# A change to a kernel

A Trainium2 kernel in raw Bass. Each change is traced through the code before it is run; then its result is given, and at the end why.

## The inputs

From the reference program:

~~~python
kernel_name = 'mk_cond_seq_d4_seqx_r4_bf9d7d'
~~~

The reference program's inputs, by name, type and shape:

~~~text
x: float32 [4, 512, 288]
cond_1152: float32 [4, 288]
L0_cond_w_adaln: float32 [288, 1728]
L0_cond_b_adaln: float32 [1728]
L0_cond_w_qkv: float32 [288, 864]
L0_cond_b_qkv: float32 [864]
L0_cond_w_proj: float32 [288, 288]
L0_cond_b_proj: float32 [288]
L0_cond_w_gate: float32 [288, 4]
L0_cond_w1: float32 [4, 288, 1152]
L0_cond_b1: float32 [4, 1152]
L0_cond_w2: float32 [4, 1152, 288]
L0_cond_b2: float32 [4, 288]
L1_cond_qkv_w: float32 [288, 864]
L1_cond_qkv_b: float32 [864]
L1_cond_out_w: float32 [288, 288]
L1_cond_out_b: float32 [288]
L1_cond_w1: float32 [288, 1152]
L1_cond_b1: float32 [1152]
L1_cond_w2: float32 [1152, 288]
L1_cond_b2: float32 [288]
L1_cond_ada_w: float32 [288, 1728]
L1_cond_ada_b: float32 [1728]
L2_cond_W_qkv: float32 [288, 864]
L2_cond_b_qkv: float32 [864]
L2_cond_W_proj: float32 [288, 288]
L2_cond_b_proj: float32 [288]
L2_cond_W_fc1: float32 [288, 1152]
L2_cond_b_fc1: float32 [1152]
L2_cond_W_fc2: float32 [1152, 288]
L2_cond_b_fc2: float32 [288]
L2_cond_W_ada: float32 [288, 1728]
L2_cond_b_ada: float32 [1728]
L3_cond_P: float32 [288, 64]
L3_cond_W: float32 [2016, 288]
L3_cond_b: float32 [2016]
~~~

## The kernel

This version passes the check below. Parts that the changes do not touch are left out, as marked.

~~~python
import concourse.bass as bass
from concourse import mybir
from contextlib import ExitStack
F32 = mybir.dt.float32
F32R = mybir.dt.float32r
BF16 = mybir.dt.bfloat16
I32 = mybir.dt.int32
ALU = mybir.AluOpType
ACT = mybir.ActivationFunctionType
AX = mybir.AxisListType
ADD = bass.bass_isa.ReduceOp.add
B, N, C = 4, 512, 288
TOK = B * N
HEADS, HD = 16, 18
HID = 4 * C
EXPERTS = 4
LAYERS = 3
P = 128
TT = N // P
NT = TOK // P
KC = C // P
TAIL = C - KC * P
T3 = 3 * TAIL
TB = T3 + 2
HG = HEADS // 4
QM = C // 96
HM = HID // P
STK = 6 * HD
PART_RUNS = [(0, 0, 3), (3, 1, 2), (5, 2, 1)]
XNW = KC * P + T3
SETS = [(0, e) for e in range(EXPERTS)] + [(1, 0), (2, 0)]
UNITS = B * HM
LN_EPS = 1e-6
SCALE = float(HD) ** -0.5
D3 = 64
SKEW = D3 * (D3 - 1) // 2
VP = 126
VT_ = SKEW // VP
TAYLOR = 11
SQUARINGS = 16
QR_OPS = 24
QR_CUTS = (22, 53)
TINY = 1e-37
CHUNK_BANK = (2, 3, 2)
QK_BANK = (0, 1, 7)
V_SET, EXPM_SET, U_SET = 1, 2, 5
EXPM_UNIT, U_UNIT = 15, UNITS - HM
PARTS = 5
O_STEPS = 11
NEXT_UNIT = (25, 27, 32)
TAIL_STEPS = {(2, 2): 0, (2, 5): 1, (3, 0): 2, (3, 2): 3, (3, 4): 4, (3, 6): 5}
P_UNIT = 31
W1_UNIT = 8 - O_STEPS
FIRST = len(TAIL_STEPS) - O_STEPS
def build(nc, x, cond, layers, l3_P, l3_W, l3_b, out):
    ctx = ExitStack()
    with ctx:
        BASE = (nc.sbuf_base + 31) // 32 * 32
        top = [BASE]
        def at(name, shape, dt, offset):
            return nc.alloc_sbuf_tensor_at(name, shape, dt, offset=offset)
        def new(name, shape, dt):
            size = 2 if dt == BF16 else 4
            for n in shape[1:]:
                size *= n
            t = at(name, shape, dt, top[0])
            top[0] += (size + 31) // 32 * 32
            return t
        def region(size):
            top[0] += size
            return top[0] - size
        XR = new("residual", [P, NT, C], F32)
        xo = region(2 * KC * TOK * 4)
        XS = at("x_split", [P, B, 2, KC, N], F32R, xo)
        OT = at("o_t", [P, B * HG, N], F32, xo)
        XT = new("x_tail", [TB, TOK], F32R)
# ... lines 77 to 79 left out
        XN = [at("x_norm0", [P, TT, XNW], F32, ra), at("x_norm1", [P, TT, XNW], F32, ra + 9728)]
        OH_ = at("o_hi", [P, KC, N], F32R, ra + 5632)
        FX = at("x_mod", [P, KC + 1, N], F32, ra + 16384)
        OL = at("o_lo", [P, KC, N], F32R, ra + 22528)
        OX = at("o_tail", [TB, N], F32R, ra + 26624)
        QR = at("qk_r", [96, 3, N], F32, ra + 22528)
        HF = at("hid_f", [P, 2, N], F32, ra + 28672)
        L3W = at("l3_w", [VP, VT_, C], F32, ra)
        SCB = at("silu_c_all", [P, B, C], F32, ra + 18432)
# ... lines 89 to 91 left out
        AS = at("skew_pm", [D3, 2, B, D3], F32, UT0 + 2048)
        NRM = at("skew_norm", [D3, 16], F32, UT0 + 4096)
        NBC = at("norm_rows", [B, 4 + D3], F32, UT0 + 4160)
        MK = at("sq_mask", [D3, 2, B, SQUARINGS], F32, UT0 + 4448)
        MKH = at("sq_half", [D3, B, SQUARINGS], F32, UT0 + 4960)
        THR = at("sq_thr", [D3, SQUARINGS], F32, UT0 + 5216)
        NW = at("wy", [D3, 8, D3], F32, UT0)
        VTR = at("v_t", [D3, C], F32, UT0 + 2048)
        ET = at("e_t", [D3, C], F32, UT0 + 3200)
        GG = at("u_rot", [P, KC + 1, B * D3], F32, UT0 + 4352)
        rb = region(59392)
        PE_ = at("probs", [P, TT, 4, N], F32, rb)
        VST = at("v_stage", [P, HG, TT, 4, 32], F32, rb + 32768)
        V = at("v", [P, NT, C], F32, rb + 40960)
        WQH = at("wqkv_hi", [P, KC, 3 * C], F32R, rb)
        WQL = at("wqkv_lo", [P, KC, 3 * C], F32R, rb + 6912)
        WQT = at("wqkv_tail", [TB, 3 * C], F32R, rb + 13824)
        PT = at("qk_parts", [96, PARTS, 3, N], BF16, rb + 17408)
# ... lines 110 to 114 left out
        TA = at("attn_branch", [P, 2, C], F32, rb + 56064)
        HH = at("hid_hi", [P, 3, N], F32R, rb + 43776)
        HL = at("hid_lo", [P, 3, N], F32R, rb + 49920)
        RAWA = new("raw_a", [P, 3 * HID], F32)
        RAWB = new("raw_b", [P, HM * C], F32)
        ADA0 = at("ada0", [P, 3, 3 * C], F32, rb + 17408)
        ADA = [RAWA[:, 0:9 * C].rearrange("p (k n) -> p k n", k=3), RAWB[:, :].rearrange("p (k n) -> p k n", k=3)]
        RAWQ = RAWA[:, 0:9 * C].rearrange("p (k n) -> p k n", k=3)
        RAW1 = RAWA[:, :].rearrange("p (k n) -> p k n", k=3)
        RAWP = RAWB[:, 0:3 * C].rearrange("p (k n) -> p k n", k=3)
        RAW2 = RAWB[:, :].rearrange("p (k n) -> p k n", k=HM)
        WPH = new("wproj_hi", [P, KC, C], F32R)
        WPL = new("wproj_lo", [P, KC, C], F32R)
        WPT = new("wproj_tail", [TB, C], F32R)
        GMSA = new("gate_msa", [P, B, C], F32)
        GMLP = new("gate_mlp", [P, B, C], F32)
        B2B = new("b2_rows", [P, 2, C], F32)
        T1 = new("branch", [P, TT, C], F32)
        GROW = at("gate_rows", [B, 2, C], F32, top[0] - TT * C * 4)
        MODC = new("mod_cols", [P, LAYERS, 4, KC + 1, B], F32)
        MV = new("ln_stats", [P, NT, 2], F32)
        BN6 = new("bn6", [P, TT, 6], F32)
        RST = new("rstd", [P, NT], F32)
        RC = new("recip", [P, HEADS], F32)
        MX = new("row_max", [P, 2, 16], F32)
        MXT = new("row_max_t", [16, 2, P], BF16)
        ONE = new("ones_bf", [16, HG, P], BF16)
        SC = new("silu_c", [97, 3, B], F32)
        SCT = new("silu_tmp", [96, 2, 3 * B], F32)
        IDN = new("ident", [P, P], F32)
        WGR = new("wgate_raw", [P, KC + 1, EXPERTS], F32)
        WGH = new("wgate_hi", [P, KC, EXPERTS], F32R)
        WGL = new("wgate_lo", [P, KC, EXPERTS], F32R)
        WGT = new("wgate_tail", [T3, EXPERTS], F32R)
        LG = new("logits", [P, NT, EXPERTS], F32)
        RK = new("rank", [P, NT, EXPERTS], F32)
        CMP = new("compare", [P, NT], F32)
        CMP2 = new("compare_pairs", [P, 2, TT, EXPERTS, EXPERTS], F32)
        LOWER = new("lower_index", [P, EXPERTS, EXPERTS], F32)
        CW = new("expert_w", [P, NT, EXPERTS], F32)
        QA = new("qr_a", [96, 3, D3], F32)
        QV = new("qr_v", [96, 3, D3], F32)
        QG = new("qr_rows_ge", [96, 3, D3], F32)
        QO = new("qr_onehot", [96, D3], F32)
        QM1 = new("qr_m", [96, 3, D3], F32)
        MHALF = new("minus_half", [P, TT], F32)
        QI = new("qr_in", [96, 2, D3], F32)
        QS = new("qr_sums", [96, 2, D3], F32)
        QC = new("qr_cols", [96, 24], F32)
        QW = new("qr_w", [96, D3], F32)
        UO = new("skew_upper", [D3, B, D3], F32)
        RR = new("rot", [D3, 2, B, D3], F32)
        VC = new("skew_col", [VP, B, VT_], F32)
        BL = new("skew_bias", [VP, VT_], F32)
        SU = new("strict_upper", [D3, D3], F32)
        UTT = new("u_t", [D3, C], F32)
        ZT = at("z_t", [D3, N], F32, ra + 22528)
        assert top[0] <= nc.sbuf_usable_end, (top[0], nc.sbuf_usable_end)
        psum = ctx.enter_context(nc.psum_tensor("psum", [P, 8, 512], F32))
        def bk(i):
            return psum[:, i, :]
        QKD = [nc.dram_tensor(f"qk_parts_d{l}", [2, 3, B, C, N], BF16, kind="Internal").ap() for l in range(LAYERS)]
        ONED = nc.dram_tensor("ones_d", [HG, 16, P], BF16, kind="Internal").ap()
        GD = [nc.dram_tensor(f"gates_d{l}", [2, B, C], F32, kind="Internal").ap() for l in range(LAYERS)]
        VD = nc.dram_tensor("skew_d", [B, SKEW], F32, kind="Internal").ap()
        SCD = nc.dram_tensor("silu_d", [B, C], F32, kind="Internal").ap()
        def sem(name):
            return ctx.enter_context(nc.semaphore(name))
# ... lines 183 to 225 left out
        s_ot = sem("o_t_copied")
        s_to = sem("o_turned")
        s_on = sem("o_normalised")
        s_pj = sem("proj_products")
        s_dvp = sem("proj_copied")
        s_xa = sem("attention_added")
        s_ms = sem("row_moments_made")
        s_rs = sem("rstd_made")
        s_xr = sem("ffn_added")
        s_wl2 = sem("wgate_split")
        s_lg = sem("gate_logits")
        s_lc = sem("gate_logits_copied")
        s_cw = sem("expert_logits_shifted")
        s_ce = sem("expert_exp")
# ... lines 240 to 251 left out
        s_p = sem("p_loaded")
        s_qr = sem("qr_steps")
        s_pace = sem("qr_pace")
        s_pp = sem("l3_products")
# ... lines 256 to 258 left out
        s_zp = sem("last_z_products")
        s_zc = sem("last_z_copied")
        s_zo = sem("last_products")
        s_fin = sem("last_added")
        s_out = sem("stored")
        LOAD = 16 * 2 * len(PART_RUNS)
        QR_END = 9 + D3 * QR_OPS
        def tn(l, s, b):
            return 12 * l + (b if s == 0 else 3 + s + 2 * b)
        def add_unit(u):
            return 6 if u < UNITS - HM else 2
        NORMS = [(0, 0, b) for b in range(B)] + [(0, 2, b) for b in range(B)] + [(1, 0, b) for b in range(B)]
        for l in range(1, LAYERS):
            due = [(HM * b + 6 - O_STEPS, (l, 2, b)) for b in range(B)]
            if l + 1 < LAYERS:
                due += [(HM * (b + 1) + add_unit(HM * (b + 1)), (l + 1, 0, b)) for b in range(B - 1)] + [(UNITS, (l + 1, 0, B - 1))]
            NORMS += [norm for _, norm in sorted(due)]
        def steps_beside(j):
            late = {1: 0, 2: 1}
            res = []
            for b in range(B):
                for k in range(O_STEPS):
                    at_ = HM * b - O_STEPS + k
                    if b == 1:
                        at_ = late.get(k, at_)
                    if at_ == j:
                        res.append((b, k))
            return res
        def first_set(l):
            return 0 if l == 0 else EXPERTS + l - 1
        def sets_of(l):
            return [f for f, (a, _) in enumerate(SETS) if a == l]
        def steps_of(l):
            return UNITS * len(sets_of(l))
        def split_pieces(l, j):
            f, u = first_set(l) + j // UNITS, j % UNITS
            pieces, more = [], f != sets_of(l)[-1]
            if more and u >= UNITS - HM:
                pieces.append(("1", f + 1, u - (UNITS - HM)))
            if more and u >= UNITS - HM + 3:
                pieces.append(("2", f + 1, u - (UNITS - HM + 3)))
            if f != first_set(l) and u < 3:
                pieces.append(("2", f, HM - 3 + u))
            return pieces
# ... lines 303 to 311 left out
        def split_done(kind, f, m):
            return split_no[(kind, f, m) if (kind, f, m) in split_no else (kind, f)] + 1
        def loads(order):
            total, res = 0, {}
            for key, n in order:
                total += 16 * n
                res[key] = total
            return res
# ... lines 320 to 329 left out
        RA, RB = loads(order_a), loads(order_b)
        def split_terms(H, L, T, XHi, XLo, XTa, wc, xc, tail):
            terms = []
            for c in range(KC):
                terms += [(H[:, c, wc], XHi[:, c, xc]), (L[:, c, wc], XHi[:, c, xc]), (H[:, c, wc], XLo[:, c, xc])]
            return terms + [(T[0:tail, wc], XTa[0:tail, xc])]
        def ada(l):
            return [ADA0, ADA[1]] if l == 0 else ADA
        def gate_rows(l, g):
            return (slice(0, B), 4 if l == 0 else 7 - g, slice(192 * g, 192 * g + C))
        QKV_CHUNKS = [(RAWQ[:, c, :], WQH[:, c, :]) for c in range(KC)] + [(RAWQ[0:TB, KC, :], WQT[:, :])]
        def qkv_cols(w, i, by_channel):
            cols = w[:, C * i:C * (i + 1)]
            if i == 2:
                return cols
            if by_channel:
                return cols.rearrange("p (g d h) -> p g d h", g=HG, h=4)
            return cols.rearrange("p (g h d) -> p g d h", g=HG, d=HD)
        block = ctx.enter_context(nc.Block())
        @block.sync
        def _(sp):
            x_v = x.rearrange("b (t p) c -> b p t c", p=P)
            def load_k288(dst, w, bias, s):
                sp.dma_start(dst[:, 0:KC, :], w[0:KC * P, :].rearrange("(k p) n -> p k n", p=P)).then_inc(s, 16)
                for r in range(3):
                    sp.dma_start(dst[r * TAIL:(r + 1) * TAIL, KC, :], w[KC * P:C, :]).then_inc(s, 16)
                for r in range(2):
                    sp.dma_start(dst[T3 + r:T3 + r + 1, KC, :], bias.unsqueeze(0)).then_inc(s, 16)
            def load_ada(l, h):
                cols, s = slice(3 * C * h, 3 * C * (h + 1)), (s_ra, s_rb)[h]
                dst = ada(l)[h]
                sp.dma_start(dst[0:96, :, :], layers[l]["ada_w"][:, cols].rearrange("(k p) n -> p k n", p=96)).then_inc(s, 16)
                sp.dma_start(dst[96:97, 0, :], layers[l]["ada_b"][cols].unsqueeze(0)).then_inc(s, 16)
            def ffn_weights(f):
                l, e = SETS[f]
                w = layers[l]
                if l == 0:
                    return w["w1"][e], w["b1"][e], w["w2"][e], w["b2"][e]
                return w["w1"], w["b1"], w["w2"], w["b2"]
            def load_w1(f):
                w1, b1, _, _ = ffn_weights(f)
                load_k288(RAW1, w1, b1, s_ra)
            def load_w2(f):
                _, _, w2, b2 = ffn_weights(f)
                sp.dma_start(RAW2, w2.rearrange("(k p) n -> p k n", p=P)).then_inc(s_rb, 16)
                sp.dma_start(B2B[:, f % 2, :], b2.partition_broadcast(P)).then_inc(s_b2[f % 2], 16)
            def store_gates(l):
                sp.wait_ge(s_gr, 2 * (l + 1))
                sp.dma_start(GD[l].rearrange("g b c -> b g c"), GROW[:, :, :]).then_inc(s_gd, 16)
            def load_gate(l, g):
                sp.wait_ge(s_gd, 16 * (l + 1))
                sp.dma_start((GMSA, GMLP)[g][:, :, :], GD[l][g].partition_broadcast(P)).then_inc((s_gm, s_gl)[g], 16)
# ... lines 382 to 403 left out
            for l in range(LAYERS):
# ... lines 405 to 407 left out
                def load_stacks(bb, g):
                    for j, q, count in PART_RUNS:
                        place = slice(HD * j, HD * (j + count))
                        rows = [QKD[l][w, :, bass.ds(bb, 1), 4 * HD * g:4 * HD * (g + 1), :].rearrange("a o (d h) t -> a (o d) (h t)", h=4) for w in range(2)]
                        sp.dma_start(Q6[place, g, :, :].rearrange("p h t -> p (h t)"), rows[0][q:q + 1].to_broadcast([count, HD, 4 * N])).then_inc(s_ld[g], 16)
                        sp.dma_start(K6[place, g, :, :].rearrange("p h t -> p (h t)"), rows[1][0:count]).then_inc(s_ld[g], 16)
                def parts_stored(b):
                    tiles = 2 * QM * (B * l + b + 1)
                    for i in range(PARTS):
                        sp.wait_ge(s_pd[i], 16 * ((tiles - i + PARTS - 1) // PARTS))
                for b in range(B):
                    for m in range(2 * QM):
# ... lines 420 to 437 left out
                def place_max(bb, g):
                    sp.wait_ge(s_mc, 16 * l + 4 * bb + g + 1)
                    sp.dma_start(Q6[STK:STK + 1, g, :, :].rearrange("o h n -> o (h n)").rearrange("o (r p) -> o r p", p=P),
                                 MXT[:, g % 2, :]).then_inc(s_mr[g % 2], 16)
# ... lines 442 to 449 left out
                def ffn_loads():
                    if l + 1 < LAYERS:
                        store_gates(l + 1)
                        sp.wait_ge(s_mod, l + 2)
                    else:
                        sp.wait_ge(s_wl, split_no["p", l] + 1)
                    load_w1(f0)
                    if f0 >= 2:
                        sp.wait_ge(s_ev, 16 * (f0 - 1))
                    load_w2(f0)
                def attention_loads(bb, last, beside=None):
                    for g in range(HG):
                        if not (last and g >= 1):
                            sp.wait_ge(s_st, 256 * l + 16 * (4 * bb + g) + 1)
                            load_stacks(bb + (g + 3) // 4, (g + 3) % 4)
                        if not (last and g == 3):
                            place_max(bb + (g + 1) // 4, (g + 1) % 4)
                        if g == 0 and beside:
                            beside()
# ... lines 469 to 472 left out
                for f in sets_of(l):
# ... lines 474 to 486 left out
                    if f == f0 and l + 1 < LAYERS:
                        sp.wait_ge(s_xa, NT * (l + 1))
                        load_gate(l + 1, 0)
                    if f == V_SET - 1:
# ... lines 491 to 506 left out
                if l + 1 < LAYERS:
                    sp.wait_ge(s_xr, NT * (sets_of(l)[-1] + 1))
                    load_gate(l + 1, 1)
            out_v = out.rearrange("b (t p) c -> b p t c", p=P)
# ... lines 511 to 515 left out
        def _(gp):
            gp.memset(IDN[:, :], 0.0).then_inc(s_qr, 1)
            gp.memset(QG[:, :, :], 1.0).then_inc(s_qr, 1)
            gp.memset(QO[:, :], 0.0).then_inc(s_qr, 1)
            gp.memset(SU[:, :], 1.0).then_inc(s_qr, 1)
            gp.memset(QC[:, :], 0.5).then_inc(s_qr, 1)
            gp.memset(MHALF[:, :], -0.5).then_inc(s_qr, 1)
            gp.wait_ge(s_qr, 6)
            gp.affine_select(out=IDN[:, :], in_=IDN[:, :], compare_op=ALU.not_equal, fill=1.0, base=0,
                             pattern=[[-1, P]], channel_multiplier=1).then_inc(s_cst, 1)
            gp.affine_select(out=QG[:, :, :], in_=QG[:, :, :], compare_op=ALU.is_ge, fill=0.0, base=0,
                             pattern=[[96, 3], [-1, D3]], channel_multiplier=1).then_inc(s_qr, 1)
            gp.affine_select(out=QO[:, :], in_=QO[:, :], compare_op=ALU.not_equal, fill=1.0, base=0,
                             pattern=[[-1, D3]], channel_multiplier=1).then_inc(s_qr, 1)
            gp.affine_select(out=SU[:, :], in_=SU[:, :], compare_op=ALU.is_gt, fill=0.0, base=0,
                             pattern=[[1, D3]], channel_multiplier=-1).then_inc(s_qr, 1)
            gp.wait_ge(s_qr, 9)
            half, vcol, oneh, sal = QC[:, 0:1], QC[:, 1:4], QC[:, 4:5], QC[:, 5:7]
            nrm, sg, sn, t_, d_, rs = (QC[:, i:i + 1] for i in range(7, 13))
            ohs, ucol, mhalf = QC[:, 13:14], QC[:, 14:17], QC[:, 17:18]
            s_, al = QC[:, 5:6], QC[:, 6:7]
            def norms(first, end):
                for n in range(first, end):
                    tiles = slice(TT * NORMS[n][2], TT * NORMS[n][2] + TT)
                    gp.wait_ge(s_ms, n + 1)
                    gp.tensor_scalar(RST[:, tiles], MV[:, tiles, 1], LN_EPS, 1.0, ALU.add, ALU.mult).then_inc(s_rs, 1)
                    gp.wait_ge(s_rs, 2 * n + 1)
                    gp.tensor_tensor(RST[:, tiles], RST[:, tiles], MHALF[:, :], ALU.pow).then_inc(s_rs, 1)
            def reflectors(first, end):
                with gp.Fori(first, end) as k:
                    done = [0]
                    def step(i, pace=False):
                        i.then_inc(s_qr, 1)
                        done[0] += 1
                        gp.wait_ge(s_qr, 9 + QR_OPS * k + done[0])
                        if pace:
                            gp.sem_inc(s_pace, 1)
                    kk = bass.ds(k, 1)
                    step(gp.memset(mhalf, -0.5))
                    step(gp.tensor_tensor(vcol, QA[:, :, kk].rearrange("p c o -> p (c o)"), QG[:, :, kk].rearrange("p c o -> p (c o)"), ALU.mult))
                    step(gp.tensor_copy(oneh, QO[:, kk]))
                    step(gp.tensor_tensor(QM1[:, :, :], QA[:, :, :], vcol.unsqueeze(2).to_broadcast([96, 3, D3]), ALU.mult))
                    step(gp.tensor_tensor(QI[:, 0, :], QM1[:, 0, :], QM1[:, 1, :], ALU.add))
                    step(gp.tensor_tensor(QI[:, 0, :], QI[:, 0, :], QM1[:, 2, :], ALU.add))
                    step(gp.tensor_tensor(QI[:, 1, :], QA[:, 0, :], oneh.to_broadcast([96, D3]), ALU.mult), pace=True)
                    step(gp.partition_all_reduce(QS[:, :, :].rearrange("p a d -> p (a d)"), QI[:, :, :].rearrange("p a d -> p (a d)"), channels=96, reduce_op=ADD))
                    step(gp.tensor_copy(sal, QS[:, :, kk].rearrange("p a o -> p (a o)")))
                    step(gp.tensor_tensor(nrm, s_, half, ALU.pow), pace=True)
                    step(gp.tensor_scalar(sg, al, 0.0, 2.0, ALU.is_ge, ALU.mult), pace=True)
                    step(gp.tensor_scalar(sn, sg, -1.0, nrm, ALU.add, ALU.mult))
                    step(gp.tensor_tensor(t_, al, sn, ALU.mult), pace=True)
                    step(gp.tensor_scalar(d_, t_, s_, TINY, ALU.add, ALU.max))
                    step(gp.tensor_tensor(rs, d_, mhalf, ALU.pow), pace=True)
                    step(gp.tensor_scalar(QW[:, :], QS[:, 1, :], sn, rs, ALU.mult, ALU.mult), pace=True)
                    step(gp.tensor_scalar(QI[:, 0, :], QS[:, 0, :], rs, 1.0, ALU.mult, ALU.mult))
                    step(gp.tensor_tensor(QW[:, :], QW[:, :], QI[:, 0, :], ALU.add))
                    step(gp.tensor_tensor(ohs, oneh, sn, ALU.mult))
                    step(gp.tensor_tensor(vcol[:, 0:1], vcol[:, 0:1], ohs, ALU.add))
                    step(gp.tensor_tensor(ucol, vcol, rs.to_broadcast([96, 3]), ALU.mult))
                    step(gp.tensor_copy(QV[:, :, kk].rearrange("p c o -> p (c o)"), ucol))
                    step(gp.tensor_tensor(QM1[:, :, :], ucol.unsqueeze(2).to_broadcast([96, 3, D3]), QW[:, :].unsqueeze(1).to_broadcast([96, 3, D3]), ALU.mult))
                    step(gp.tensor_tensor(QA[:, :, :], QA[:, :, :], QM1[:, :, :], ALU.subtract))
                    assert done[0] == QR_OPS
            norms(0, B)
            gp.wait_ge(s_p, 16)
            reflectors(0, QR_CUTS[0])
            norms(B, 2 * B)
            reflectors(*QR_CUTS)
            norms(2 * B, 3 * B)
            reflectors(QR_CUTS[1], D3)
            norms(3 * B, len(NORMS))
        @block.scalar
        def _(act):
            def mod_row(l, g):
                if g == 0:
                    act.wait_ge(s_m0, 2 * l + 2)
                else:
                    act.wait_ge(s_mod, l + 1)
                if g == 1:
                    act.wait_ge(s_mc_, l + 2)
                act.activation(GROW[:, g, :], psum[gate_rows(l, g)], ACT.Copy).then_inc(s_gr, 1)
            def split_hi_qkv(l):
                act.wait_ge(s_ra, RA["q", l])
                for w in range(3):
                    for raw, H in QKV_CHUNKS:
                        act.activation(qkv_cols(H, w, True), qkv_cols(raw, w, False), ACT.Copy).then_inc(s_wsp, 1)
            def split_hi(kind, n, raw, H, T, s, value):
                act.wait_ge(s, value)
                if T is None:
                    act.activation(H[:, :, :], raw, ACT.Copy).then_inc(s_wsp, 1)
                else:
                    act.activation(H[:, :, :], raw[:, 0:KC, :], ACT.Copy)
                    act.activation(T[0:TB, :], raw[0:TB, KC, :], ACT.Copy).then_inc(s_wsp, 1)
            def split_hi_tile(kind, f, m):
# ... lines 610 to 615 left out
                else:
# ... lines 617 to 620 left out
                    else:
                        act.wait_ge(s_f2, NT * f)
                    act.activation(W2H[:, m, :], RAW2[:, m, :], ACT.Copy).then_inc(s_wsp, 1)
            def turned(l, s, b, chunks=range(KC + 1)):
                n = tn(l, s, b)
                for c in chunks:
# ... lines 627 to 637 left out
                    if s == 1:
                        if b >= 1:
                            act.wait_ge(s_pj, NT * l + TT * b)
                        dst = OH_[:, c, :] if c < KC else OX[0:T3, :]
                    else:
                        dst = XS[:, b, 0, c, :] if c < KC else XT[0:T3, N * b:N * b + N]
                    act.activation(dst, FX[0:rows, c, :], ACT.Copy).then_inc(s_hi, 1)
            def qk_part1(i):
                act.wait_ge(s_r1, i + 1)
                act.activation(PT[:, i % PARTS, 1, :], QR[:, i % 3, :], ACT.Copy).then_inc(s_p2, 1)
            def qk_parts(l, b):
# ... lines 649 to 660 left out
                values(l, b, (2, 3))
            def values(l, b, tiles):
                for t in tiles:
                    i = NT * l + TT * b + t
                    act.wait_ge(s_vm, i + 1)
                    act.activation(V[:, TT * b + t, :], psum[:, 5 + i % 2, 0:C], ACT.Copy).then_inc(s_v, 1)
            def o_t(l, i):
                act.wait_ge(s_av, 64 * l + 4 * i + 4)
                act.activation(OT[:, bass.ds(i, 1), :].rearrange("p o n -> p (o n)"), bk(6), ACT.Copy).then_inc(s_ot, 1)
            def attention(l, bb, g, first=False):
                i = 4 * bb + g
                for v in range(16):
                    act.wait_ge(s_st, 256 * l + 16 * i + v + 1)
                    if v % 4 == 0 and not first:
                        act.wait_ge(s_av, 64 * l + 4 * i + v // 4 - 3)
                    act.activation(PE_[:, v // 4, v % 4, :], psum[:, 4 + v % 2, :], ACT.Exp, scale=SCALE).then_inc(s_e, 1)
                    if v == 3 and first and l + 1 < LAYERS:
                        mod_row(l + 1, 1)
                    if v == 7 and not first:
                        o_t(l, 4 * bb + (g - 1))
            act.wait_ge(s_in, 48)
            act.activation(SCT[:, 0, :], SC[0:96, :, :].rearrange("p k b -> p (k b)"), ACT.Exp, scale=-1.0).then_inc(s_sce, 1)
            for l in range(LAYERS):
# ... lines 684 to 718 left out
                for j in range(FIRST, J):
# ... lines 720 to 738 left out
                    if l == 0 and 0 <= j < UNITS and j % HM == 7:
                        act.wait_ge(s_cw, j // HM + 1)
                        tiles = slice(TT * (j // HM), TT * (j // HM + 1))
                        act.activation(CW[:, tiles, :], LG[:, tiles, :], ACT.Exp).then_inc(s_ce, 1)
                    if l + 1 < LAYERS and j == J - UNITS + P_UNIT:
                        split_hi("p", l + 1, RAWP, WPH, WPT, s_rb, RB["p", l + 1])
# ... lines 745 to 750 left out
            def last_x(b):
                for c in range(KC + 1):
                    rows = P if c < KC else TAIL
                    act.wait_ge(s_zt, 3 * b + c + 1)
                    if b >= 1:
                        act.wait_ge(s_zp, b)
                    act.activation(FX[0:rows, c, :], psum[0:rows, c, :], ACT.Copy).then_inc(s_zf, 1)
# ... lines 758 to 766 left out
        def _(pe):
            def products(dst, terms, stop=True):
                for n, (a, r) in enumerate(terms):
                    i = pe.matmul(dst, a, r, start=(n == 0), stop=(n == len(terms) - 1))
                return i
            MOD_PRODUCTS = 4 * (KC + 1) + 2
            MOD_HALF = 2 * (KC + 1)
            FIRST_MODS = [*range(MOD_HALF), MOD_PRODUCTS - 2]
            LAST_MODS = [*range(MOD_HALF, 2 * MOD_HALF), MOD_PRODUCTS - 1]
            def mod(l, n):
# ... lines 777 to 793 left out
                for k in range(3):
                    K = 97 if k == 0 else 96
# ... lines 796 to 817 left out
            def qkv(l, b):
                pe.wait_ge(s_lo, tn(l, 0, b) + 1)
                for m in range(2 * QM):
# ... lines 821 to 825 left out
                    if l >= 1 and b == 0 and m == 2:
                        pe.wait_ge(s_ev, NT * (sets_of(l - 1)[-1] + 1))
                    products(psum[0:96, QK_BANK[i % 3], :], split_terms(WQH, WQL, WQT, XS[:, b, 0], XS[:, b, 1], XT[:, N * b:N * b + N],
                                                                        slice(96 * m, 96 * m + 96), slice(0, N), TB)).then_inc(s_qk, 1)
                if b == 0:
                    pe.wait_ge(s_wl, split_no["q", l, 3 * (KC + 1) - 1] + 1)
# ... lines 832 to 838 left out
            def l_first_scores(bb, g, u):
                return isinstance(bb, int) and bb == 0 and g == 0 and u == 0
# ... lines 841 to 853 left out
            def turn_max(l, bb, g):
                i = 4 * bb + g
                pe.wait_ge(s_mx, 128 * l + 8 * (i + 1))
                pe.wait_ge(s_mc, 16 * l + i)
                pe.transpose(psum[0:16, 7, 0:P], MX[:, g % 2, :], IDN[:, :]).then_inc(s_mt, 1)
            def scores_t(l, bb, g, v, first):
                i = 4 * bb + g
                if v == 0:
                    pe.wait_ge(s_mr[g % 2], 128 * l + 16 * (2 * bb + g // 2 + 1))
                if not first or v >= 2:
                    pe.wait_ge(s_e, 256 * l + 16 * i + v - 1)
                kt, h = v // 4, v % 4
                pe.matmul(psum[:, 4 + v % 2, :], K6[0:STK + 1, g % 4, h, P * kt:P * kt + P], Q6[0:STK + 1, g % 4, h, :], start=True, stop=True).then_inc(s_st, 1)
            def use_probs(l, bb, g, kt, half, first):
                i = 4 * bb + g
                if half == 0:
# ... lines 870 to 878 left out
                if half == 1:
                    mm.then_inc(s_av, 1)
            def attention(l, bb, g, first=False, last=False):
                for u in range(8):
                    scores_t(l, bb, g, 2 * u, first)
# ... lines 884 to 896 left out
            def turn_o(l, b, t):
                i = NT * l + TT * b + t
                if t == 0:
                    pe.wait_ge(s_ot, 16 * l + 4 * (b + 1))
                if t <= 1:
                    pe.wait_ge(s_fx, 3 * tn(l, 1, b) - t)
                if t >= 2:
                    pe.wait_ge(s_on, i - 1)
                for g in range(HG):
                    mm = pe.transpose(psum[:, 2 + t % 2, P * g:P * g + P], OT[:, 4 * b + g, P * t:P * t + P], IDN[:, :])
                mm.then_inc(s_to, 1)
            def proj(l, b, t):
                i = NT * l + TT * b + t
                if t == 0:
                    pe.wait_ge(s_lo, tn(l, 1, b) + 1)
                    if b == 0:
                        pe.wait_ge(s_wl, split_no["p", l] + 1)
                if t >= 2:
                    pe.wait_ge(s_dvp, i - 1)
                terms = split_terms(WPH, WPL, WPT, OH_, OL, OX, slice(0, C), slice(P * t, P * t + P), TB)
                products(psum[:, 2 + t % 2, 0:C], [(r, a) for a, r in terms]).then_inc(s_pj, 1)
            def logits(b):
                pe.wait_ge(s_lo, tn(0, 2, b) + 1)
                pe.wait_ge(s_wl2, 1)
                if b + 1 < B:
                    pe.wait_ge(s_dvp, TT * (b + 2))
                for t in range(TT):
                    terms = split_terms(WGH, WGL, WGT, XS[:, b, 0], XS[:, b, 1], XT[:, N * b:N * b + N],
                                        slice(0, EXPERTS), slice(P * t, P * t + P), T3)
                    mm = products(psum[:, 3, EXPERTS * t:EXPERTS * t + EXPERTS], [(r, a) for a, r in terms])
                mm.then_inc(s_lg, 1)
            def to_ffn(l, b, k):
                if k in (0, 1):
                    turn_o(l, b, 2 * k)
                    turn_o(l, b, 2 * k + 1)
                elif k in (2, 8):
                    turn(l, 1 if k == 2 else 2, b, (0, 1))
                elif k in (3, 9):
                    turn(l, 1 if k == 3 else 2, b, (2,))
                elif k in (4, 5):
                    proj(l, b, 2 * (k - 4))
                    proj(l, b, 2 * (k - 4) + 1)
            def hidden(f, u):
                l = SETS[f][0]
                b, m = u // HM, u % HM
                i = UNITS * f + u
                if b == 0:
                    pe.wait_ge(s_wl, split_done("1", f, m))
                if m == 0:
                    pe.wait_ge(s_lo, tn(l, 2, b) + 1)
                if i >= 2:
                    pe.wait_ge(s_g, i - 1)
                products(bk(i % 2), split_terms(W1H, W1L, W1T, XS[:, b, 0], XS[:, b, 1], XT[:, N * b:N * b + N],
                                                slice(P * m, P * m + P), slice(0, N), TB)).then_inc(s_f1, 1)
            def second(f, u):
                b, m = u // HM, u % HM
# ... lines 953 to 966 left out
            def l3_begin(n):
                pe.wait_ge(s_pv, n)
# ... lines 969 to 985 left out
            def u_step(n):
                if n == 0:
                    pe.wait_ge(s_qr, QR_END)
                l3_begin(EXPM_STEPS + n)
                o = psum[0:D3, 3, 0:D3]
# ... lines 991 to 1015 left out
            def turn_last(b):
                pe.wait_ge(s_xr, NT * (len(SETS) - 1) + TT * (b + 1))
                if b == 0:
                    pe.wait_ge(s_g, UNITS * len(SETS))
                    pe.wait_ge(s_pv, EXPM_STEPS + U_STEPS)
                for c in range(KC + 1):
                    rows = P if c < KC else TAIL
                    if b >= 1:
                        pe.wait_ge(s_zf, 3 * b - 2 + c)
                    for t in range(TT):
                        mm = pe.transpose(psum[0:rows, c, P * t:P * t + P], XR[:, TT * b + t, P * c:P * c + rows], IDN[:, :])
                    mm.then_inc(s_zt, 1)
            def change_last(b):
                pe.wait_ge(s_zc, b + 1)
                for t in range(TT):
                    if b == 0:
                        pe.wait_ge(s_ev, NT * len(SETS))
                    else:
                        pe.wait_ge(s_fin, TT * (b - 1) + t + 1)
                    pe.matmul(psum[:, 4 + t, 0:C], ZT[:, P * t:P * t + P], UTT[:, :], start=True, stop=True).then_inc(s_zo, 1)
# ... lines 1036 to 1039 left out
            for l in range(LAYERS):
# ... lines 1041 to 1057 left out
                for g in range(2):
                    for u in range(8):
                        scores(l, 0, g, u)
                        if g == 0 and u == 0:
                            pe.wait_ge(s_v, NT * (l + 1))
                        if (g, u) == (1, 1):
                            if l + 1 < LAYERS:
# ... lines 1065 to 1111 left out
        def _(dve):
            steps = [0]
            def link(i):
                i.then_inc(s_dv, 1)
                steps[0] += 1
                dve.wait_ge(s_dv, steps[0])
            def mods(l, vecs=range(4)):
                early = l == 0 and 0 in vecs
                dve.wait_ge(*((s_m0, 1) if early else (s_mod, l + 1)))
                mp = psum[:, 4 if l == 0 and not early else 6, P:P + 4 * (KC + 1) * B].rearrange("p (v n) -> p v n", v=4)
                mc = MODC[:, l, :, :, :].rearrange("p v c b -> p v (c b)")
                shift, scale = slice(vecs[0], vecs[-1] + 1, 2), slice(vecs[1], vecs[-1] + 1, 2)
                full, tail = slice(0, KC * B), slice(KC * B, (KC + 1) * B)
                for to, rows, cols in ((0, P, full), *((r * TAIL, TAIL, tail) for r in range(3))):
                    dve.tensor_copy(mc[to:to + rows, shift, cols], mp[0:rows, shift, cols])
                    i = dve.tensor_scalar(mc[to:to + rows, scale, cols], mp[0:rows, scale, cols], 1.0, None, ALU.add)
                i.then_inc(s_mc_, 1)
            def split_lo_qkv(l, w):
                for n, (raw, H) in enumerate(QKV_CHUNKS):
                    dve.wait_ge(s_wsp, split_no["q", l, (KC + 1) * w + n] + 1)
                    if n < KC:
                        L, rows = WQL[:, n, :], slice(0, P)
                    else:
                        L, rows = WQT[:, :], slice(2 * TAIL, T3 + 1)
                    dve.tensor_tensor(qkv_cols(L[rows], w, True), qkv_cols(raw[rows], w, False),
                                      qkv_cols(H[rows], w, True).bitcast(F32), ALU.subtract).then_inc(s_wl, 1)
            def split_lo(key, raw, H, L, T):
                n = split_no[key]
                dve.wait_ge(s_wsp, n + 1)
                if T is None:
                    dve.tensor_tensor(L[:, :, :], raw, H[:, :, :].bitcast(F32), ALU.subtract).then_inc(s_wl, 1)
                    return
                dve.tensor_tensor(L[:, :, :], raw[:, 0:KC, :], H[:, :, :].bitcast(F32), ALU.subtract)
                dve.tensor_tensor(T[2 * TAIL:T3 + 1, :], raw[2 * TAIL:T3 + 1, KC, :], T[2 * TAIL:T3 + 1, :].bitcast(F32), ALU.subtract).then_inc(s_wl, 1)
            def stats(b, l, s, tiles=range(TT)):
                n = NORMS.index((l, s, b))
                if n >= 1:
                    dve.wait_ge(s_ms, n)
                for t in tiles:
                    i = dve.bn_stats(BN6[:, t, :], XR[:, TT * b + t, :])
                link(i)
                for t in tiles:
                    i = dve.bn_aggr(MV[:, TT * b + t, :], BN6[:, t, :])
                if tiles[-1] == TT - 1:
                    i.then_inc(s_ms, 1)
            def normalise(l, s, b):
                n = tn(l, s, b)
                if s == 2 and b == 0:
                    dve.wait_ge(s_st, 256 * (l + 1))
                dve.wait_ge(s_rs, 2 * NORMS.index((l, s, b)) + 2)
                if n >= 2:
                    dve.wait_ge(s_tr, 3 * (n - 1))
                for t in range(TT):
                    i = dve.tensor_scalar(XN[n % 2][:, t, 0:C], XR[:, TT * b + t, :], MV[:, TT * b + t, 0:1], RST[:, TT * b + t:TT * b + t + 1],
                                          ALU.subtract, ALU.mult)
                link(i)
                tails(n)
            def tails(n):
                for r in range(2):
                    i = dve.tensor_copy(XN[n % 2][:, :, C + TAIL * r:C + TAIL * (r + 1)], XN[n % 2][:, :, KC * P:C])
                i.then_inc(s_xn, 1)
            def low(l, s, b):
                n = tn(l, s, b)
                dve.wait_ge(s_hi, 3 * n + 2)
                if s == 1:
                    H, L, T, cols = OH_[:, :, :], OL[:, :, :], OX, slice(0, N)
                    if b == 0:
                        dve.memset(OX[T3:TB, :].bitcast(F32), 1.0)
                    if b >= 1:
                        dve.wait_ge(s_pj, NT * l + TT * b)
                else:
                    H, L, T, cols = XS[:, b, 0], XS[:, b, 1], XT, slice(N * b, N * b + N)
# ... lines 1184 to 1186 left out
            def qk_part2(i):
                dve.wait_ge(s_p2, i + 1)
                dve.tensor_tensor(PT[:, i % PARTS, 2, :], QR[:, i % 3, :], PT[:, i % PARTS, 1, :], ALU.subtract).then_inc(s_p3, 1)
# ... lines 1190 to 1202 left out
            def row_max(l, bb, g, u):
                i = 4 * bb + g
                dve.wait_ge(s_s, 128 * l + 8 * i + u + 1)
                o = 2 * (u % 2)
                dve.tensor_reduce(MX[:, g % 2, 2 * u:2 * u + 2], psum[:, o:o + 2, :], AX.X, ALU.max).then_inc(s_mx, 1)
            def stage(l, bb, g):
                i = 4 * bb + g
                dve.wait_ge(s_mt, 16 * l + i + 1)
                dve.tensor_scalar(MXT[:, g % 2, :], psum[0:16, 7, 0:P], -1.0, None, ALU.mult).then_inc(s_mc, 1)
                src = V[:, bass.ds(TT * bb, TT), 4 * HD * g:4 * HD * (g + 1)].rearrange("p t (h d) -> p t h d", d=HD)
                dst = VST[:, g, :, :, 0:HD]
                dve.tensor_copy(dst, src).then_inc(s_vs, 1)
            def attention(l, bb, last):
                for g in range(HG):
                    for u in range(8):
                        if not (last and g >= 2):
                            row_max(l, bb + (g + 2) // 4, (g + 2) % 4, u)
                        if u == 2 and not (last and g == 3):
                            stage(l, bb + (g + 1) // 4, (g + 1) % 4)
                        if last and (g, u) in TAIL_STEPS:
                            to_ffn(l, 0, TAIL_STEPS[g, u])
            def o_rows(l, b, tiles):
                n = tn(l, 1, b)
                for t in tiles:
# ... lines 1227 to 1237 left out
                if tiles[-1] == TT - 1:
                    dve.wait_ge(s_on, NT * l + TT * b + TT)
                    tails(n)
            def turned_o(l, chunks):
                n = tn(l, 1, 0)
                for c in chunks:
                    rows = P if c < KC else T3
                    dve.wait_ge(s_tr, 3 * n + c + 1)
                    dve.tensor_copy(FX[0:rows, c, :], psum[0:rows, CHUNK_BANK[c], :]).then_inc(s_fx, 1)
                    if c == 0:
                        dve.wait_ge(s_st, 256 * l + 240)
                    dve.wait_ge(s_fx, 3 * n + c + 1)
                    dst = OH_[:, c, :] if c < KC else OX[0:T3, :]
                    dve.tensor_copy(dst, FX[0:rows, c, :]).then_inc(s_hi, 1)
            def attn_add(l, b, tiles):
                if b == 0 and tiles[0] == 0:
                    dve.wait_ge(s_gm, 16 * (l + 1))
                for t in tiles:
                    dve.wait_ge(s_pj, NT * l + TT * b + t + 1)
                    dve.tensor_tensor(TA[:, t % 2, :], psum[:, 2 + t % 2, 0:C], GMSA[:, b, :], ALU.mult).then_inc(s_dvp, 1)
                done = NT * l + TT * b + tiles[-1] + 1
                dve.wait_ge(s_dvp, done)
                rows = XR[:, TT * b + tiles[0]:TT * b + tiles[-1] + 1, :]
                dve.tensor_tensor(rows, rows, TA[:, :, :], ALU.add).then_inc(s_xa, 2)
                dve.wait_ge(s_xa, done)
            def to_ffn(l, b, k):
                if k in (0, 1):
# ... lines 1265 to 1295 left out
            def gate_weights(b):
                cw, rk, cmp = CW[:, TT * b:TT * b + TT, :], RK[:, TT * b:TT * b + TT, :], CMP[:, TT * b:TT * b + TT]
                dve.wait_ge(s_ce, b + 2)
                link(dve.tensor_tensor(cw, cw, rk, ALU.mult))
                link(dve.tensor_reduce(cmp, cw, AX.X, ALU.add))
                link(dve.reciprocal(cmp, cmp))
                link(dve.tensor_tensor(cw, cw, cmp.unsqueeze(2).to_broadcast([P, TT, EXPERTS]), ALU.mult))
            def split_lo_tile(kind, f, m):
                dve.wait_ge(s_wsp, split_done(kind, f, m))
                if kind == "2":
                    dve.tensor_tensor(W2L[:, m, :], RAW2[:, m, :], W2H[:, m, :].bitcast(F32), ALU.subtract).then_inc(s_wl, 1)
                    return
                cols = slice(P * m, P * m + P)
                dve.tensor_tensor(W1L[:, :, cols], RAW1[:, 0:KC, cols], W1H[:, :, cols].bitcast(F32), ALU.subtract)
                dve.tensor_tensor(W1T[2 * TAIL:T3 + 1, cols], RAW1[2 * TAIL:T3 + 1, KC, cols], W1T[2 * TAIL:T3 + 1, cols].bitcast(F32), ALU.subtract).then_inc(s_wl, 1)
# ... lines 1311 to 1324 left out
            def ffn_take(f, b):
                grp = B * f + b
                l = SETS[f][0]
                if b == 0:
                    dve.wait_ge(s_b2[f % 2], 16 * (f // 2 + 1))
                    if f == first_set(l) and l + 1 < LAYERS:
                        dve.wait_ge(s_gd, 16 * (l + 2))
                for t in range(TT):
                    dve.wait_ge(s_f2, TT * grp + t + 1)
                    dve.tensor_tensor(T1[:, t, :], psum[:, 4 + t, 0:C], B2B[:, f % 2, :], ALU.add).then_inc(s_ev, 1)
            def ffn_add(f, b):
                l, e = SETS[f]
# ... lines 1337 to 1342 left out
                link(i)
                dve.tensor_tensor(XR[:, TT * b:TT * b + TT, :], XR[:, TT * b:TT * b + TT, :], T1[:, :, :], ALU.add).then_inc(s_xr, TT)
                dve.wait_ge(s_xr, NT * f + TT * (b + 1))
                if f == sets_of(l)[-1] and l + 1 < LAYERS and b < B - 1:
                    stats(b, l + 1, 0)
            def skew_entries(u):
                if u == 0:
                    dve.wait_ge(s_l3, 48)
                t, half = u // 2, u % 2
                for b in (2 * half, 2 * half + 1):
                    link(dve.scalar_tensor_tensor(L3J[:, :], L3W[:, t, :], 1.0, SCB[0:VP, b, :], ALU.mult, ALU.mult, accum_out=VC[:, b, t:t + 1]))
                if u == 2 * VT_ - 1:
                    dve.tensor_tensor(VC[:, :, :], VC[:, :, :], BL[:, :].unsqueeze(1).to_broadcast([VP, B, VT_]), ALU.add).then_inc(s_vc, 1)
            def expm_constants(n):
                if n < 8:
                    i = dve.tensor_copy(ID8[:, n, :], IDN[0:D3, 0:D3])
                for j in (2 * n, 2 * n + 1):
                    i = dve.memset(THR[:, j:j + 1], float(2 ** j))
                link(i)
# ... lines 1362 to 1436 left out
            sc = SC[0:96, :, :].rearrange("p k b -> p (k b)")
            dve.tensor_tensor(sc, sc, SCT[:, 1, :], ALU.mult).then_inc(s_sc, 2)
            def first_stats(b):
                dve.wait_ge(s_x[b], 16)
                stats(b, 0, 0)
# ... lines 1442 to 1446 left out
            for l in range(LAYERS):
# ... lines 1448 to 1476 left out
                qkv(l, 3)
                dve.wait_ge(s_v, NT * (l + 1))
                for g in range(2):
                    for u in range(8):
# ... lines 1481 to 1531 left out
            for b in range(B):
                for t in range(TT):
                    i = TT * b + t
                    dve.wait_ge(s_zo, i + 1)
                    dve.tensor_tensor(XR[:, i, :], XR[:, i, :], psum[:, 4 + t, 0:C], ALU.add).then_inc(s_fin, 1)
EXPM_START = UNITS * EXPM_SET + EXPM_UNIT
EXPM_STEPS = 3 + TAYLOR - 1 + SQUARINGS
U_STEPS = 18
_L = [dict(ada_w="L0_cond_w_adaln", ada_b="L0_cond_b_adaln", qkv_w="L0_cond_w_qkv", qkv_b="L0_cond_b_qkv",
# ... lines 1541 to 1546 left out
def kernel(**inputs):
# ... lines 1548 to 1553 left out
    for name, a in inputs.items():
        a = np.ascontiguousarray(a)
        arrays[f"in_{name}"] = a
        aps[name] = nc.dram_tensor(f"in_{name}", a.shape, mb.dt.from_np(a.dtype), kind="ExternalInput").ap()
    out = nc.dram_tensor("out", inputs["x"].shape, mb.dt.float32, kind="ExternalOutput").ap()
# ... lines 1559 to 1563 left out
~~~

## The check

Each version is built for the chip and then run in the instruction-level simulator with its race detector on. The run must end, and the outputs must be finite and agree with the reference within bounds. A version can fail by a data race, a semaphore race, a deadlock, NaN or inf, wrong values, a read of memory that it has not written, or a refusal by the build. The simulator fills memory that was never written with NaN and refuses most reads of bytes that still belong to an earlier tile.

## Change 1, to the kernel above

~~~diff
--- before.py
+++ after.py
@@ -39,7 +39,8 @@
 TAYLOR = 11
 SQUARINGS = 16
 QR_OPS = 24
-QR_CUTS = (22, 53)
+RSQRT_SEED = float(0x5F3759DF - (1 << 30) - (1 << 22))
+RSQRT_STEPS = 3
 TINY = 1e-37
 CHUNK_BANK = (2, 3, 2)
 QK_BANK = (0, 1, 7)
@@ -135,6 +136,10 @@
         MV = new("ln_stats", [P, NT, 2], F32)
         BN6 = new("bn6", [P, TT, 6], F32)
         RST = new("rstd", [P, NT], F32)
+        RSI = at("rstd_bits", [P, NT], I32, top[0] - 64)
+        RSH = new("minus_half_var", [P, TT], F32)
+        RSHI = at("minus_half_var_bits", [P, TT], I32, top[0] - 32)
+        RSQ = new("rstd_square", [P, TT], F32)
         RC = new("recip", [P, HEADS], F32)
         MX = new("row_max", [P, 2, 16], F32)
         MXT = new("row_max_t", [16, 2, P], BF16)
@@ -157,7 +162,6 @@
         QG = new("qr_rows_ge", [96, 3, D3], F32)
         QO = new("qr_onehot", [96, D3], F32)
         QM1 = new("qr_m", [96, 3, D3], F32)
-        MHALF = new("minus_half", [P, TT], F32)
         QI = new("qr_in", [96, 2, D3], F32)
         QS = new("qr_sums", [96, 2, D3], F32)
         QC = new("qr_cols", [96, 24], F32)
@@ -229,8 +233,6 @@
         s_pj = sem("proj_products")
         s_dvp = sem("proj_copied")
         s_xa = sem("attention_added")
-        s_ms = sem("row_moments_made")
-        s_rs = sem("rstd_made")
         s_xr = sem("ffn_added")
         s_wl2 = sem("wgate_split")
         s_lg = sem("gate_logits")
@@ -262,17 +264,11 @@
         s_fin = sem("last_added")
         s_out = sem("stored")
         LOAD = 16 * 2 * len(PART_RUNS)
-        QR_END = 9 + D3 * QR_OPS
+        QR_END = 8 + D3 * QR_OPS
         def tn(l, s, b):
             return 12 * l + (b if s == 0 else 3 + s + 2 * b)
         def add_unit(u):
             return 6 if u < UNITS - HM else 2
-        NORMS = [(0, 0, b) for b in range(B)] + [(0, 2, b) for b in range(B)] + [(1, 0, b) for b in range(B)]
-        for l in range(1, LAYERS):
-            due = [(HM * b + 6 - O_STEPS, (l, 2, b)) for b in range(B)]
-            if l + 1 < LAYERS:
-                due += [(HM * (b + 1) + add_unit(HM * (b + 1)), (l + 1, 0, b)) for b in range(B - 1)] + [(UNITS, (l + 1, 0, B - 1))]
-            NORMS += [norm for _, norm in sorted(due)]
         def steps_beside(j):
             late = {1: 0, 2: 1}
             res = []
@@ -519,8 +515,7 @@
             gp.memset(QO[:, :], 0.0).then_inc(s_qr, 1)
             gp.memset(SU[:, :], 1.0).then_inc(s_qr, 1)
             gp.memset(QC[:, :], 0.5).then_inc(s_qr, 1)
-            gp.memset(MHALF[:, :], -0.5).then_inc(s_qr, 1)
-            gp.wait_ge(s_qr, 6)
+            gp.wait_ge(s_qr, 5)
             gp.affine_select(out=IDN[:, :], in_=IDN[:, :], compare_op=ALU.not_equal, fill=1.0, base=0,
                              pattern=[[-1, P]], channel_multiplier=1).then_inc(s_cst, 1)
             gp.affine_select(out=QG[:, :, :], in_=QG[:, :, :], compare_op=ALU.is_ge, fill=0.0, base=0,
@@ -529,25 +524,18 @@
                              pattern=[[-1, D3]], channel_multiplier=1).then_inc(s_qr, 1)
             gp.affine_select(out=SU[:, :], in_=SU[:, :], compare_op=ALU.is_gt, fill=0.0, base=0,
                              pattern=[[1, D3]], channel_multiplier=-1).then_inc(s_qr, 1)
-            gp.wait_ge(s_qr, 9)
+            gp.wait_ge(s_qr, 8)
             half, vcol, oneh, sal = QC[:, 0:1], QC[:, 1:4], QC[:, 4:5], QC[:, 5:7]
             nrm, sg, sn, t_, d_, rs = (QC[:, i:i + 1] for i in range(7, 13))
             ohs, ucol, mhalf = QC[:, 13:14], QC[:, 14:17], QC[:, 17:18]
             s_, al = QC[:, 5:6], QC[:, 6:7]
-            def norms(first, end):
-                for n in range(first, end):
-                    tiles = slice(TT * NORMS[n][2], TT * NORMS[n][2] + TT)
-                    gp.wait_ge(s_ms, n + 1)
-                    gp.tensor_scalar(RST[:, tiles], MV[:, tiles, 1], LN_EPS, 1.0, ALU.add, ALU.mult).then_inc(s_rs, 1)
-                    gp.wait_ge(s_rs, 2 * n + 1)
-                    gp.tensor_tensor(RST[:, tiles], RST[:, tiles], MHALF[:, :], ALU.pow).then_inc(s_rs, 1)
             def reflectors(first, end):
                 with gp.Fori(first, end) as k:
                     done = [0]
                     def step(i, pace=False):
                         i.then_inc(s_qr, 1)
                         done[0] += 1
-                        gp.wait_ge(s_qr, 9 + QR_OPS * k + done[0])
+                        gp.wait_ge(s_qr, 8 + QR_OPS * k + done[0])
                         if pace:
                             gp.sem_inc(s_pace, 1)
                     kk = bass.ds(k, 1)
@@ -576,14 +564,8 @@
                     step(gp.tensor_tensor(QM1[:, :, :], ucol.unsqueeze(2).to_broadcast([96, 3, D3]), QW[:, :].unsqueeze(1).to_broadcast([96, 3, D3]), ALU.mult))
                     step(gp.tensor_tensor(QA[:, :, :], QA[:, :, :], QM1[:, :, :], ALU.subtract))
                     assert done[0] == QR_OPS
-            norms(0, B)
             gp.wait_ge(s_p, 16)
-            reflectors(0, QR_CUTS[0])
-            norms(B, 2 * B)
-            reflectors(*QR_CUTS)
-            norms(2 * B, 3 * B)
-            reflectors(QR_CUTS[1], D3)
-            norms(3 * B, len(NORMS))
+            reflectors(0, D3)
         @block.scalar
         def _(act):
             def mod_row(l, g):
@@ -1144,21 +1126,25 @@
                 dve.tensor_tensor(L[:, :, :], raw[:, 0:KC, :], H[:, :, :].bitcast(F32), ALU.subtract)
                 dve.tensor_tensor(T[2 * TAIL:T3 + 1, :], raw[2 * TAIL:T3 + 1, KC, :], T[2 * TAIL:T3 + 1, :].bitcast(F32), ALU.subtract).then_inc(s_wl, 1)
             def stats(b, l, s, tiles=range(TT)):
-                n = NORMS.index((l, s, b))
-                if n >= 1:
-                    dve.wait_ge(s_ms, n)
                 for t in tiles:
                     i = dve.bn_stats(BN6[:, t, :], XR[:, TT * b + t, :])
                 link(i)
                 for t in tiles:
                     i = dve.bn_aggr(MV[:, TT * b + t, :], BN6[:, t, :])
                 if tiles[-1] == TT - 1:
-                    i.then_inc(s_ms, 1)
+                    link(i)
+                    rsqrt(slice(TT * b, TT * b + TT))
+            def rsqrt(tiles):
+                link(dve.tensor_scalar(RSH[:, :], MV[:, tiles, 1], LN_EPS, -0.5, ALU.add, ALU.mult))
+                link(dve.tensor_scalar(RSI[:, tiles], RSHI[:, :], -0.5, RSQRT_SEED, ALU.mult, ALU.add))
+                for _ in range(RSQRT_STEPS):
+                    link(dve.tensor_tensor(RSQ[:, :], RST[:, tiles], RST[:, tiles], ALU.mult))
+                    link(dve.tensor_tensor(RSQ[:, :], RSQ[:, :], RSH[:, :], ALU.mult))
+                    link(dve.scalar_tensor_tensor(RST[:, tiles], RSQ[:, :], 1.5, RST[:, tiles], ALU.add, ALU.mult))
             def normalise(l, s, b):
                 n = tn(l, s, b)
                 if s == 2 and b == 0:
                     dve.wait_ge(s_st, 256 * (l + 1))
-                dve.wait_ge(s_rs, 2 * NORMS.index((l, s, b)) + 2)
                 if n >= 2:
                     dve.wait_ge(s_tr, 3 * (n - 1))
                 for t in range(TT):
~~~

### Trace

1. The diff in order.
- Constants: `QR_CUTS` goes; `RSQRT_SEED` and `RSQRT_STEPS = 3` arrive.
- SBUF: `RSI` (I32) at `top[0] - 64` after `RST`; `RSH`; `RSHI` (I32) at `top[0] - 32`; `RSQ`; `MHALF` goes.
- Semaphores `s_ms` and `s_rs` and list `NORMS` go; `QR_END` becomes 8 + 64·24.
- GpSimd: one memset fewer, waits 6→5 and 9→8, step base 9→8, `norms` gone, one call `reflectors(0, D3)`.
- VectorE: `stats` loses its `s_ms` wait and increment, and ends in `link(i)` plus `rsqrt`; `normalise` loses its `s_rs` wait.

2. Do the aliases fall on the intended bytes? `NT` = 2048/128 = 16, so `RST` has 64 bytes per partition, already a multiple of 32, and `top[0] - 64` is its start. `RSH` has `TT` = 4 floats, 16 bytes rounded to 32, so `top[0] - 32` is its start. `RSI` is 16 int32 words, `RSHI` is 4. Both views coincide word for word with their float tensors and are 4-byte aligned.

3. Space. `RSH` 32 plus `RSQ` 32 minus `MHALF` 32 is +32 bytes per partition. The total includes the left-out lines 77 to 79 (the `ra` region), and `nc.sbuf_base` and `nc.sbuf_usable_end` have no printed values, so it cannot be formed. The printed allocations come to about 179,200 bytes before `ra`, and `HF` at `ra + 28672` with 4096 bytes makes `ra` at least 32,768. That is near 212,000 of roughly 208 KiB (212,992), before the base. The layout is tight; 32 bytes is small, but the limit remains an unproved point.

4. Is the bit trick right? `RSH` = (var + eps)·(−0.5), a negative float. Its word read as signed int32 is −2^31 + bits(v) − 2^23, since halving lowers the exponent by one. Times −0.5 this is 2^30 − bits(v)/2 + 2^22. Adding `RSQRT_SEED` = 0x5F3759DF − 2^30 − 2^22 leaves 0x5F3759DF − bits(v)/2, the usual seed. For v = 1: 1597463007 − 532676608 = 1064786399, a float near 0.966.

5. The Trainium skill's VectorE page says compute is FP32 internally and integers are exact only below 2^24. Does that spoil the seed? The word, near −1.08e9, rounds in units of 64 or 128; the result rounds in units of at most 128. An error of about a hundred mantissa steps of 2^23 is near 1e-5 relative, far below the seed's own 3.4 percent. The result is positive and below 2^31 for any var ≥ 0 with eps 1e-6, so the int32 output does not overflow.

6. Newton. `RSQ` = y², then y²·(−v/2), then (`RSQ` + 1.5)·y. That is the right recurrence. Errors run about 3.4e-2, 1.8e-3, 5e-6, then fp32 rounding. Three steps reach the accuracy of the old `pow`. The argument order (out, in0, scalar, in1, op0, op1) matches the existing call in `skew_entries`. Writing `RST` over its own input `in1` is the same access pattern element for element.

7. Operand legality: all tensors are SBUF, start at partition 0 and have 4 columns; `MV[:, tiles, 1]` is a stepped [P, 4] read, as GpSimd made it before. With equal start quadrants, the VectorE rule about two SBUF inputs in different quadrants does not apply.

8. Read after write on VectorE. The skill warns that the DRAIN does not make a same-engine read safe. `link` does `i.then_inc(s_dv, 1)` and then `dve.wait_ge(s_dv, steps[0])`, so every `rsqrt` instruction is complete before its successor. The last `bn_aggr` is linked before `RSH` is computed. Four `bn_aggr` precede that link, but only the last increments; VectorE's queue is strict FIFO, and the old `s_ms` increment likewise sat on the last one. The float write of `RSH` before the int read of `RSHI` has a link between; so has the `RSI` write before the first `RST` read. Nothing is read unwritten.

9. Does losing the `s_ms` wait expose `BN6`? It kept a new `bn_stats` off a `BN6` row that an older `bn_aggr` still read. Now a full `stats` ends in 1 + 2 + 9 = 12 waited increments after its last `bn_aggr`, so the next call is clear. With split `tiles`, the second call uses other rows. Closed by `link(i)`.

10. Does `normalise` still see a ready `RST`? Its removed wait was for GpSimd's `pow`. The producer is now the same engine, and its last `scalar_tensor_tensor` is linked. Overwriting `RST` or `MV` later is a write after the `tensor_scalar` reads in `normalise`, whose last instruction is linked too; `stats(b, l + 1, 0)` stands after further links in `ffn_add`.

11. Is `steps[0]`, a Python counter, safe with the added links? It would break in a runtime loop. The old `stats` already called `link` once and used `NORMS.index((l, s, b))` with b a Python number, so its calls are unrolled. Every added increment is matched by the next value.

12. GpSimd counts. Five memsets: 5, `wait_ge(s_qr, 5)`. `IDN` increments `s_cst`; `QG`, `QO`, `SU` bring `s_qr` to 8, `wait_ge(s_qr, 8)`. Trip k = 0: waits 9 to 32. k = 31: 8 + 744 = 752, then 753 to 776. k = 63: from 1520 to 1544 = `QR_END`. `assert done[0] == QR_OPS` holds 24. PE's `wait_ge(s_qr, QR_END)` is met exactly.

13. Can one uninterrupted `reflectors` stall or touch something early? It waits only on `s_p` and its own `s_qr`; its buffers `QA`, `QV`, `QG`, `QO`, `QM1`, `QI`, `QS`, `QC`, `QW` are all private `new` allocations. Finishing earlier overwrites nothing shared. The waiters on `s_pace`, if any, are not printed; it still gets 6 per trip, 384 in all.

14. The removed `s_rs` wait also ordered VectorE after GpSimd's `SU`, `IDN` and `QG` setup. Does a VectorE reader lean on that? `IDN` is read in `expm_constants`, long after PE transposes with `IDN` whose results VectorE waits for; PE's `s_cst` wait itself is in left-out code. `SU`'s reader is left out; work gated on `QR_END` would follow it. No printed line shows an unordered read, and no printed line still names `MHALF`, `NORMS`, `s_ms` or `s_rs`.

15. Weighing. The arithmetic, aliases, counts and same-engine ordering all close. The riskiest new access is the int32 read of `RSHI` and the `RST` read after the `RSI` write; `dve.wait_ge(s_dv, steps[0])` closes both. What remains is the 32-byte growth against an unseen limit and the unseen reader of `SU`. The forecast is a pass.

Verdict before the run: it passes the check (chance of passing: 87 in 100).

### Result

The version read memory that it had not written, or went out of bounds.

~~~text
RuntimeError: Attempt to read data for sbuf tensor minus_half_var_bits_109 (id: 66) accessed memory that's potentially conflicting with
  - minus_half_var_108 (line 62, 
~~~

## Trying a fix

The message says that a read through `minus_half_var_bits`, id 66, which is `RSHI`, touched memory potentially conflicting with `minus_half_var`, which is `RSH`; the rest of the list is cut. In `rsqrt` the first `tensor_scalar` writes those bytes as `RSH`, and the next reads them as `RSHI`, a second allocation at `top[0] - 32` that has never been written. The link between them orders the accesses, but the bytes still belong to `RSH`. The line `RSHI = at(...)` and its use set it off. A repair must read the same tensor under another dtype, which `.bitcast` does elsewhere in the kernel, as in `H[:, :, :].bitcast(F32)`. The same slip follows at once: `RSI` is written and `RST` then read. Both views need it.

~~~diff
--- before.py
+++ after.py
@@ -137,7 +137,5 @@
         BN6 = new("bn6", [P, TT, 6], F32)
         RST = new("rstd", [P, NT], F32)
-        RSI = at("rstd_bits", [P, NT], I32, top[0] - 64)
         RSH = new("minus_half_var", [P, TT], F32)
-        RSHI = at("minus_half_var_bits", [P, TT], I32, top[0] - 32)
         RSQ = new("rstd_square", [P, TT], F32)
         RC = new("recip", [P, HEADS], F32)
@@ -1137,5 +1135,5 @@
             def rsqrt(tiles):
                 link(dve.tensor_scalar(RSH[:, :], MV[:, tiles, 1], LN_EPS, -0.5, ALU.add, ALU.mult))
-                link(dve.tensor_scalar(RSI[:, tiles], RSHI[:, :], -0.5, RSQRT_SEED, ALU.mult, ALU.add))
+                link(dve.tensor_scalar(RST[:, tiles].bitcast(I32), RSH[:, :].bitcast(I32), -0.5, RSQRT_SEED, ALU.mult, ALU.add))
                 for _ in range(RSQRT_STEPS):
                     link(dve.tensor_tensor(RSQ[:, :], RST[:, tiles], RST[:, tiles], ALU.mult))
~~~

Each int32 access now belongs to the float tensor that holds the bytes, so `RSH` is written and read as one tensor, and so is `RST`. Offsets, sizes and increments stay as they were, and no allocation grows. The printed bitcasts go from F32R to F32; this one goes to I32, also four bytes wide. The integer conversion had not yet run, and a left-out reader of `SU` may have leaned on a removed wait. A pass is likely. Chance of passing: 85 in 100.

The patched version passed the check.

The run confirms that the build, the race detector and the value check accept the bitcast views; it was not run on a chip. The patch quiets the check: bytes, arithmetic and increments stay the same, and nothing of the change is given up. The two views were patched together, so the need for the one on `RST` is not proven. The forecast's word on a left-out reader of `SU` was a guess.

## Why change 1 failed

The deciding rule comes from the check and the message: for most reads, this one included, bytes have to be read through the tensor that last wrote them. Equal addresses and a completed wait do not satisfy it. Before the change `RST` had one name and one dtype: GpSimd wrote it as F32, `pow` included, and `normalise` read it as F32, so no second tensor was needed.

On a chip the code points to no harm from the alias: both names give the same address and `link` waits on `s_dv` between write and read, the semaphore that the skill's VectorE page asks for. Only the checker objects; the edit satisfies its bookkeeping without changing the data flow. A chip was not run.

The trace in hindsight. Step 2 showed that "Both views coincide word for word with their float tensors" and treated that as sufficient. Step 8 then closed with "Nothing is read unwritten". Both assumed that ownership follows addresses. The check's text refuses bytes "that still belong to an earlier tile", and searching the printed diff for a writer of `RSHI` finds none.

The passing kernel also overlaps tensors, but the printed pattern differs: `GROW` lies over `T1`, yet `mod_row` writes `GROW` under that name before `store_gates` reads it. For a change of dtype the kernel reinterprets the same tensor, as `split_lo` does.

Step 15 named the right accesses as the riskiest and repeated the error: `dve.wait_ge(s_dv, steps[0])` gives order, not ownership. The open points of steps 3 and 14, the 32 bytes and the reader of `SU`, are unchanged in the patched version, which met the check. The seed, Newton and `s_qr` counts recount correctly.

To carry over. When a change adds a second SBUF tensor at another's address to reread its bits, check that each read, under either name, goes through the name that last wrote the bytes; order and equal addresses do not satisfy this simulator, while a `bitcast` of the written tensor does.
